# A change to a kernel

A Trainium2 kernel in Tile for eight cores. Each change is traced through the code before it is run; then its result is given, and at the end why.

## The reference

~~~python
import numpy as np
import jax
import jax.numpy as jnp
def _softmax(x, axis=-1):
    return jax.nn.softmax(x, axis=axis)
def _gelu(x):
    return jax.nn.gelu(x, approximate=True)
def _silu(x):
    return jax.nn.silu(x)
def _sigmoid(x):
    return jax.nn.sigmoid(x)
def _layernorm(x, axis=-1, eps=1e-5):
    m = jnp.mean(x, axis=axis, keepdims=True)
    v = jnp.var(x, axis=axis, keepdims=True)
    return (x - m) / jnp.sqrt(v + eps)
def _scatter_add(tgt, idx, src, axis=0):
    return tgt.at[idx].add(src)
def _segment_sum(src, seg, n):
    return jax.ops.segment_sum(src, seg, n)
kernel_name = 'mk_conv_preact_d1_conv_nhwc128_6d1b78'
def setup_float32(seed: int = 0):
    np.random.seed(seed)
    _w = jnp.asarray
    def _rec_inputs():
        import jax
        import jax.numpy as jnp
        _gk = jax.random.key(0)
        x = -0.000125 + 0.9999 * jax.random.normal(jax.random.fold_in(_gk, 1), (16, 64, 256, 128), jnp.float32)
        return x
    x = _rec_inputs()
    def _L0_conv_setup():
        import jax, jax.numpy as jnp
        import numpy as np
        NUM_HEAD = 2
        key = jax.random.key(0)
        k1, k2, k3 = jax.random.split(key, 3)
        B, G, L, C = (16, 64, 256, 128)
        x = jax.random.normal(k1, (B, G, L, C), dtype=jnp.float32)
        W_qkv = jax.random.normal(k2, (3 * C, C), dtype=jnp.float32) * C ** (-0.5)
        b_qkv = jax.random.normal(k3, (3 * C,), dtype=jnp.float32) * 0.02
        return {'x': x, 'W_qkv': W_qkv, 'b_qkv': b_qkv}
    _L0_conv_all = _L0_conv_setup()
    _L0_conv_in = {k: v for k, v in _L0_conv_all.items() if k in ('W_qkv', 'b_qkv', )}
    del _L0_conv_all
    return {
        "x": x,
        "L0_conv_W_qkv": _L0_conv_in["W_qkv"],
        "L0_conv_b_qkv": _L0_conv_in["b_qkv"],
    }
def reference_float32(x, L0_conv_W_qkv, L0_conv_b_qkv):
    import jax
    import jax.numpy as jnp
    def _L0_conv_ref(x, W_qkv, b_qkv):
        import jax, jax.numpy as jnp
        import numpy as np
        NUM_HEAD = 2
        B, G, L, C = x.shape
        H = NUM_HEAD
        c = C // H
        scale = C ** 0.5
        qkv = jnp.einsum('bglc,dc->bgld', x, W_qkv) + b_qkv
        qkv = qkv.reshape(B, G, L, 3, H, c).transpose(3, 0, 1, 4, 2, 5)
        q, k, v = (qkv[0], qkv[1], qkv[2])
        score = jnp.einsum('bghlc,bghmc->bghlm', q, k) / scale
        score = jax.nn.softmax(score, axis=-1)
        out = jnp.einsum('bghlm,bghmc->bghlc', score, v)
        out = out.transpose(0, 1, 3, 2, 4).reshape(B, G, L, C)
        return out
    def _gn(v, G=32, eps=1e-5):
        B_, H_, W_, C_ = v.shape
        g = v.reshape(B_, H_, W_, G, C_ // G)
        m = jnp.mean(g, axis=(1, 2, 4), keepdims=True)
        s = jnp.var(g, axis=(1, 2, 4), keepdims=True)
        return ((g - m) / jnp.sqrt(s + eps)).reshape(v.shape)
    def _ln_c(v, eps=1e-6):
        m = jnp.mean(v, axis=-1, keepdims=True)
        s = jnp.var(v, axis=-1, keepdims=True)
        return (v - m) / jnp.sqrt(s + eps)
    def _ln_t(v, eps=1e-5):
        m = jnp.mean(v, axis=-1, keepdims=True)
        s = jnp.var(v, axis=-1, keepdims=True)
        return (v - m) / jnp.sqrt(s + eps)
    def _to_tokens(v):
        B_, H_, W_, C_ = v.shape
        return v.reshape(B_, H_ * W_, C_)
    def _from_tokens(t, like):
        return t.reshape(like.shape)
    x = x + _L0_conv_ref(_gn(x), L0_conv_W_qkv, L0_conv_b_qkv)
    return x
_drawn_inputs = setup_float32
def setup_float32(seed=0):
    import zlib
    import numpy as np
    out = dict(_drawn_inputs(seed))
    spreads = {}
    factors = {}
    for name, (base, spread) in spreads.items():
        noise = np.random.default_rng([zlib.crc32(name.encode()), seed]).standard_normal(out[name].shape)
        drawn = base * np.exp(spread * noise) if base else spread * noise
        out[name] = jnp.asarray(drawn.astype(out[name].dtype))
    for name, factor in factors.items():
        out[name] = (out[name] * factor).astype(out[name].dtype)
    return out
def setup_inputs():
    return {k: jnp.asarray(v).astype(jnp.bfloat16) for k, v in setup_float32(0).items()}
def reference(**inputs):
    out = reference_float32(**{k: v.astype(jnp.float32) for k, v in inputs.items()})
    return jax.tree.map(lambda v: v.astype(jnp.bfloat16), out)
~~~

## The kernel

This version passes the check below.

~~~python
import concourse.bass as bass
import concourse.tile as tile
from concourse import mybir
from concourse.libnrt import PhysicalAddress, get_dma_mask_from_physical, logical_to_physical_core_id
from concourse.masks import make_identity
F32 = mybir.dt.float32
BF = mybir.dt.bfloat16
ALU = mybir.AluOpType
ACTF = mybir.ActivationFunctionType
AX = mybir.AxisListType
NC = 8
G8 = [list(range(NC))]
NBATCH = 16
GPC = 8
S = 3
V_BUFS = 3
N_UNITS = NBATCH * GPC // 2
rounds = [(0, 1), (1, 2), (2, 4)] + [(4 * b, 4 * b + 4) for b in range(1, NBATCH - 1)] + [(60, 62), (62, 63), (63, 64)]
round_of = {u: r for r, (lo, hi) in enumerate(rounds) for u in range(lo, hi)}
STAT_GROUPS = [[0], [1, 2], [3]] + [[b, b + 1] for b in range(4, NBATCH, 2)]
def input_shard_spec():
    return {}
def kernel(tc, ins, outs):
    nc = tc.nc
    x, W, bqkv = ins["x"], ins["L0_conv_W_qkv"], ins["L0_conv_b_qkv"]
    out = outs[0]
    B, G, L, C = x.shape
    scale = float(C) ** -0.5
    xv = x.rearrange("b g (p j) c -> b p g (j c)", j=2)
    ov = out.rearrange("b g (p j) c -> b p g (j c)", j=2)
    import contextlib
    with contextlib.ExitStack() as st:
        const = st.enter_context(tc.sbuf_pool(name="const", bufs=1))
        work = st.enter_context(tc.sbuf_pool(name="work", bufs=3))
        spool = st.enter_context(tc.sbuf_pool(name="spool", bufs=1))
        small = st.enter_context(tc.sbuf_pool(name="small", bufs=2))
        ps_s = st.enter_context(tc.psum_pool(name="ps_s", bufs=2))
        ps_o = st.enter_context(tc.psum_pool(name="ps_o", bufs=1))
        ps_a = st.enter_context(tc.psum_pool(name="ps_a", bufs=2))
        w_sb = const.tile([128, 3, 128], BF, name="w_sb")
        nc.scalar.dma_start(out=w_sb[:], in_=W.rearrange("(t d) c -> d t c", t=3))
        b_sb = const.tile([3, 128], BF, name="b_sb")
        nc.scalar.dma_start(out=b_sb[:], in_=bqkv.rearrange("(t d) -> t d", t=3))
        bv_row = const.tile([1, 128], BF, name="bv_row")
        nc.scalar.dma_start(out=bv_row[:], in_=bqkv[256:384].rearrange("(o d) -> o d", o=1))
        pid = nc.sync.snap(nc.sync.partition_id())
        g0 = nc.sync.snap(pid * GPC)
        xs = [const.tile([128, GPC, 256], BF, name=f"x{b}") for b in range(NBATCH)]
        for h in range(4):
            nc.sync.dma_start(out=xs[0][:, 2 * h:2 * h + 2, :], in_=xv[0][:, bass.ds(g0 + 2 * h, 2), :])
        is0 = nc.sync.snap(pid == 0)
        def load(b):
            nc.sync.dma_start(out=xs[b][:], in_=xv[b][:, bass.ds(g0, GPC), :])
        load(1)
        load(2)
        def gated_load(b):
            nc.vector.memset(xs[b][0:1, 0, 0:2], 0.0)
            load(b)
        warm = const.tile([128, 512], BF, name="warm")
        nc.vector.memset(warm[:], 0.0)
        ident = const.tile([128, 128], BF, name="ident")
        make_identity(nc, ident[:])
        identf = const.tile([128, 128], F32, name="identf")
        nc.vector.tensor_copy(identf[:], ident[:])
        blk = const.tile([128, 128], F32, name="blk")
        nc.vector.reduce_sum(
            blk[:, 0:32], ident[:].rearrange("p (g e) -> p g e", e=4), axis=AX.X)
        blk2 = const.tile([128, 32, 4], F32, name="blk2")
        nc.vector.tensor_copy(blk2[:], blk[:, 0:32].unsqueeze(2).to_broadcast([128, 32, 4]))
        n_el = float(4 * G * L)
        sel = const.tile([2 * NC, 2], F32, name="sel")
        nc.vector.reduce_sum(sel[:], identf[0:2 * NC, 0:2 * NC].rearrange("p (r t) -> p t r", t=2), axis=AX.X)
        nc.vector.tensor_scalar(sel[:], sel[:], 1.0 / n_el, None, op0=ALU.mult)
        ones_c = const.tile([128, 1], BF, name="ones_c")
        nc.vector.memset(ones_c[:], 1.0)
        ones_r = const.tile([1, 128], BF, name="ones_r")
        nc.vector.memset(ones_r[:], 1.0)
        mhalf = const.tile([128, 16], F32, name="mhalf")
        nc.gpsimd.memset(mhalf[:], -0.5)
        vbufs = []
        for i in range(V_BUFS):
            v = const.tile([128, 4, 2, 65], BF, name=f"v{i}")
            nc.gpsimd.memset(v[:, :, :, 64:65], 1.0)
            vbufs.append(v)
        wT = const.tile([128, 3, 128], BF, name="wT")
        bT = const.tile([128, 3], F32, name="bT")
        bv = const.tile([128, 128], F32, name="bv")
        def prepare_weights():
            pw = ps_a.tile([128, 1024], BF, name="pa", tag="pa")
            for t in range(3):
                nc.tensor.transpose(pw[:, t * 128:(t + 1) * 128], w_sb[:, t, :], ident[:])
            nc.vector.tensor_copy(wT[:].rearrange("p t d -> p (t d)"), pw[:, 0:384])
            pb = ps_a.tile([128, 1024], BF, name="pa", tag="pa")
            nc.tensor.transpose(pb[:, 0:3], b_sb[:], ident[0:3, 0:3])
            nc.vector.tensor_copy(bT[:], pb[:, 0:3])
            pbv = ps_a.tile([128, 512], F32, name="pa", tag="pa")
            nc.tensor.matmul(pbv[:, 0:128], lhsT=ones_r[:], rhs=bv_row[:], start=True, stop=True)
            nc.vector.tensor_copy(bv[:], pbv[:, 0:128])
        mv = const.tile([128, NBATCH, 2], F32, name="mv")
        acc = ps_o.tile([128, 2, 512], F32, name="acc")
        xt = acc[:].rearrange("p n f -> p (n f)").bitcast(BF).rearrange("p (n f) -> p n f", n=2)[:, :, 768:1024]
        SG = {}
        def gram_pe(gi, i):
            b = STAT_GROUPS[gi][i]
            pg = ps_a.tile([128, 512], F32, name="pa", tag="pa")
            n = GPC * 2
            for k in range(n):
                ch = xs[b][:, k // 2, (k % 2) * 128:(k % 2) * 128 + 128]
                nc.tensor.matmul(pg[:, 0:128], lhsT=ch, rhs=ch, start=(k == 0), stop=(k == n - 1), skip_group_check=True)
                nc.tensor.matmul(pg[:, 128:129], lhsT=ch, rhs=ones_c[:], start=False, stop=(k == n - 1), skip_group_check=True)
            SG["pg", b] = pg
        def gram_dve(gi, i):
            b = STAT_GROUPS[gi][i]
            pg = SG.pop(("pg", b))
            sm = small.tile([128, 2], F32, name="sm")
            dg = small.tile([128, 128], F32, name="dg")
            nc.vector.tensor_tensor(dg[:], pg[:, 0:128], identf[:], op=ALU.mult)
            nc.vector.tensor_copy(sm[:, 0:1], pg[:, 128:129])
            nc.vector.reduce_sum(sm[:, 1:2], dg[:], axis=AX.X)
            SG["sm", b] = sm
        def group_pe(gi, i):
            b = STAT_GROUPS[gi][i]
            pst = ps_a.tile([128, 512], F32, name="pa", tag="pa")
            nc.tensor.matmul(pst[0:2, 0:128], lhsT=SG.pop(("sm", b))[:], rhs=blk2[:].rearrange("p g e -> p (g e)"), start=True, stop=True)
            SG["pst", b] = pst
        def group_dve(gi, i):
            bs = STAT_GROUPS[gi]
            nb, b = len(bs), bs[i]
            if i == 0:
                SG["mine", gi] = spool.tile([2, nb, 128], F32, name=f"mine{gi}", tag=f"mine{nb}")
                SG["every", gi] = spool.tile([2 * NC, nb, 128], F32, name=f"every{gi}", tag=f"every{nb}")
            nc.vector.tensor_copy(SG["mine", gi][:, i, :], SG.pop(("pst", b))[0:2, 0:128])
        def send_stats(gi):
            mine, every = SG["mine", gi], SG["every", gi]
            with tc.collective(replica_groups=G8, shared_outs=[every[:]], sems=1, stream="stat") as cc:
                inc = cc.remote_dma_broadcast_einops(
                    every[:].rearrange("p n f -> p (n f)"), mine[:].rearrange("p n f -> p (n f)"),
                    remote_sem=cc.sems[0], repeat="R p f -> S (R p) f")
                cc.wait_inc(cc.sems[0], inc, acquire=[every[:]])
        def stats_pe(gi):
            every, bs = SG["every", gi], STAT_GROUPS[gi]
            pe = ps_a.tile([128, 512], F32, name="pa", tag="pa")
            for i in range(len(bs)):
                nc.tensor.matmul(pe[:, 2 * i:2 * i + 2], lhsT=every[:, i, :], rhs=sel[:], start=True, stop=True)
            SG["pe", gi] = pe
        def stats_fin(gi):
            bs = STAT_GROUPS[gi]
            nb = len(bs)
            m = small.tile([128, nb, 2], F32, name="m", tag=f"m{nb}")
            nc.vector.tensor_copy(m[:].rearrange("p n t -> p (n t)"), SG.pop(("pe", gi))[:, 0:2 * nb])
            eng = nc.gpsimd
            var = small.tile([128, nb], F32, name="var", tag=f"var{nb}")
            eng.tensor_tensor(var[:], m[:, :, 0], m[:, :, 0], op=ALU.mult)
            eng.tensor_tensor(var[:], m[:, :, 1], var[:], op=ALU.subtract)
            eng.tensor_scalar(var[:], var[:], 0.0, 1e-5, op0=ALU.max, op1=ALU.add)
            eng.tensor_tensor(mv[:, bs[0]:bs[0] + nb, 1], var[:], mhalf[:, 0:nb], op=ALU.pow)
            eng.tensor_copy(mv[:, bs[0]:bs[0] + nb, 0], m[:, :, 0])
        def gram(gi, i):
            for f in (gram_pe, gram_dve, group_pe, group_dve):
                f(gi, i)
        def finish_stats(gi):
            stats_pe(gi)
            stats_fin(gi)
        rz_all = const.tile([128, N_UNITS, 8], F32, name="rz_all")
        T = {}
        def tr(u):
            if u >= N_UNITS:
                return
            b, p = u // 4, u % 4
            for i in range(4):
                nc.tensor.transpose(xt[:, i // 2, (i % 2) * 128:(i % 2) * 128 + 128], xs[b][:, 2 * p + i // 2, (i % 2) * 128:(i % 2) * 128 + 128], ident[:])
        def norm(u):
            if u >= N_UNITS:
                return
            b = u // 4
            xn = work.tile([128, 512], BF, name="xn")
            nc.vector.tensor_scalar(xn[:].rearrange("p (n f) -> p n f", n=2), xt, mv[:, b, 0:1], mv[:, b, 1:2], op0=ALU.subtract, op1=ALU.mult)
            T["xn", u] = xn
        def k_pe(u):
            if u >= N_UNITS:
                return
            pk = ps_a.tile([128, 512], F32, name="pa", tag="pa")
            nc.tensor.matmul(pk[:], lhsT=wT[:, 1, :], rhs=T["xn", u][:], start=True, stop=True)
            T["pk", u] = pk
        def q_pe(u):
            if u >= N_UNITS:
                return
            pq = ps_a.tile([128, 512], F32, name="pa", tag="pa")
            nc.tensor.matmul(pq[:], lhsT=wT[:, 0, :], rhs=T["xn", u][:], start=True, stop=True)
            T["pq", u] = pq
        def k_act(u):
            if u >= N_UNITS:
                return
            k = work.tile([128, 512], BF, name="k")
            nc.scalar.activation(k[:], T.pop(("pk", u))[:], ACTF.Identity, bias=bT[:, 1:2])
            T["k", u] = k
        def q_dve(u):
            if u >= N_UNITS:
                return
            q = work.tile([128, 512], BF, name="q")
            nc.vector.tensor_scalar(q[:], T.pop(("pq", u))[:], bT[:, 0:1], None, op0=ALU.add)
            T["q", u] = q
        def v_pe(u):
            if u >= N_UNITS:
                return
            xn = T.pop(("xn", u))
            pv = ps_a.tile([128, 512], F32, name="pa", tag="pa")
            for i in range(4):
                nc.tensor.matmul(pv[:, i * 128:(i + 1) * 128], lhsT=xn[:, i * 128:(i + 1) * 128], rhs=wT[:, 2, :], start=True, stop=True)
            T["pv", u] = pv
        def v_dve(u):
            if u >= N_UNITS:
                return
            v = vbufs[u % V_BUFS]
            nc.vector.tensor_tensor(
                v[:, :, :, 0:64], T.pop(("pv", u))[:].rearrange("p (i h c) -> p i h c", i=4, h=2),
                bv[:].rearrange("p (o h c) -> p o h c", o=1, h=2).to_broadcast([128, 4, 2, 64]), op=ALU.add)
        def score(u, n):
            if u >= N_UNITS:
                return
            q, k = T["q", u], T["k", u]
            s = ps_s.tile([128, 2, 2, 256], F32, name="s")
            for m in range(2):
                for h in range(2):
                    nc.tensor.matmul(
                        s[:, h, m, :], lhsT=k[h * 64:h * 64 + 64, n * 256 + m * 128:n * 256 + m * 128 + 128],
                        rhs=q[h * 64:h * 64 + 64, n * 256:n * 256 + 256], start=True, stop=True)
            T["s", u, n] = s
        def expo(u, n):
            if u >= N_UNITS:
                return
            p = work.tile([128, 2, 2, 256], BF, name="p", bufs=4)
            nc.scalar.activation(p[:], T.pop(("s", u, n))[:], ACTF.Exp, scale=scale)
            T["p", u, n] = p
        def attend(u, n):
            if not 0 <= u < N_UNITS:
                return
            p, v = T.pop(("p", u, n)), vbufs[u % V_BUFS]
            for j in range(2):
                for h in range(2):
                    g = j * 2 + h
                    for m in range(2):
                        nc.tensor.matmul(
                            acc[:, n, g * 65:g * 65 + 65], lhsT=p[:, h, m, j * 128:j * 128 + 128],
                            rhs=v[:, n * 2 + m, h, :], start=(m == 0), stop=(m == 1))
        ov4 = acc[:, :, 0:260].rearrange("p n (g e) -> p n g e", e=65)
        def rz_of(u):
            return rz_all[:, u, :].rearrange("p (n g o) -> p n g o", n=2, o=1)
        def recip(u):
            if 0 <= u < N_UNITS:
                nc.vector.reciprocal(rz_of(u), ov4[:, :, :, 64:65])
        def divide(u):
            if 0 <= u < N_UNITS:
                t = work.tile([128, 2, 4, 64], F32, name="t", bufs=4)
                nc.vector.tensor_tensor(t[:], ov4[:, :, :, 0:64], rz_of(u).to_broadcast([128, 2, 4, 64]), op=ALU.mult)
                T["t", u] = t
        def residual(u):
            if not 0 <= u < N_UNITS:
                return
            b, pr = u // 4, u % 4
            r = round_of[u]
            lo = rounds[r][0]
            if u == lo:
                T["ot", r] = work.tile([128, GPC * 256], BF, name="ot")
            o_t = T["ot", r]
            nc.gpsimd.tensor_tensor(
                o_t[:, (u - lo) * 512:(u - lo + 1) * 512], T.pop(("t", u))[:].rearrange("p n g c -> p (n g c)"),
                xs[b][:, 2 * pr:2 * pr + 2, :].rearrange("p n f -> p (n f)"), op=ALU.add)
            if u == rounds[r][1] - 1:
                send_round(r, T.pop(("ot", r)))
        recv = [[const.tile([128, GPC * 256], BF, name=f"recv{s}_{k}") for k in range(NC - 1)] for s in range(S)]
        piggy = {}
        def send_round(r, o_t):
            lo, hi = rounds[r]
            gi = piggy.get(r)
            stat = [SG["every", gi][:]] if gi is not None else []
            b, p0, w = lo // 4, lo % 4, (hi - lo) * 512
            rs = recv[r % S]
            with tc.collective(replica_groups=G8, shared_outs=[t[:] for t in rs] + stat, sems=1 + len(stat), alternate_barrier_sems=True) as cc:
                if stat:
                    mine, every = SG["mine", gi], SG["every", gi]
                    inc = cc.remote_dma_broadcast_einops(
                        every[:].rearrange("p n f -> p (n f)"), mine[:].rearrange("p n f -> p (n f)"),
                        remote_sem=cc.sems[1], repeat="R p f -> S (R p) f")
                    cc.wait_inc(cc.sems[1], inc, acquire=stat)
                for arm in tc.SwitchCoreId([mybir.EngineType.Pool], n=128):
                    rank = arm.logical % NC
                    if rank == 0:
                        cc.wait_entry_barrier(synchronizes=[t[:] for t in rs])
                        n = 0
                        for lg in range(1, NC):
                            src = logical_to_physical_core_id(arm.logical + lg, 0, trn_type="TRN2")
                            n += bin(get_dma_mask_from_physical(src, arm.pa.phys)).count("1")
                        cc.wait_inc(cc.sems[0], n, acquire=[t[:] for t in rs])
                    else:
                        root = logical_to_physical_core_id(arm.logical - rank, 0, trn_type="TRN2")
                        mask = get_dma_mask_from_physical(arm.pa.phys, root)
                        cc.remote_dma(rs[rank - 1][:, 0:w], o_t[:, 0:w], remote_sem=cc.sems[0],
                                      pid=PhysicalAddress.from_phys(root).pnc, routing_id=arm.pa.rid, dma_engine_mask=mask)
            ng = 2 * (hi - lo)
            step = min(ng, 4)
            for k in range(NC):
                src = (o_t if k == 0 else rs[k - 1])[:, 0:w].rearrange("p (n f) -> p n f", f=256)
                gs = k * GPC + 2 * p0
                for i in range(0, ng, step):
                    nc.sync.dma_start(out=ov[b][:, gs + i:gs + i + step, :], in_=src[:, i:i + step, :], cond=is0)
        ET = mybir.EngineType
        pe_todo, dve_todo, end_todo = {}, {}, {}
        def plan(gi, grams, r, fin):
            for i, at in enumerate(grams):
                pe_todo.setdefault(at, []).append(lambda i=i: gram_pe(gi, i))
                dve_todo.setdefault(at, []).append(lambda i=i: gram_dve(gi, i))
                pe_todo.setdefault(at + 1, []).insert(0, lambda i=i: group_pe(gi, i))
                dve_todo.setdefault(at + 1, []).insert(0, lambda i=i: group_dve(gi, i))
            piggy[r] = gi
            pe_todo.setdefault(fin, []).insert(0, lambda: stats_pe(gi))
            dve_todo.setdefault(fin, []).insert(0, lambda: stats_fin(gi))
        plan(2, [2], 2, 7)
        plan(3, [5, 6], 3, 12)
        plan(4, [9, 10], 4, 18)
        plan(5, [15, 17], 6, 26)
        plan(6, [22, 25], 8, 34)
        plan(7, [30, 33], 10, 42)
        plan(8, [38, 41], 12, 50)
        loads = {u: u + 5 for u in range(6, NBATCH - 5)}
        def warm_up(n):
            wp = ps_s.tile([128, 2, 2, 256], F32, name="s")
            for _ in range(n):
                nc.tensor.matmul(wp[:, 0, :, :].rearrange("p m l -> p (m l)"), lhsT=warm[:, 0:128], rhs=warm[:], start=True, stop=True)
        with tc.manual_schedule(engines={ET.PE, ET.Activation, ET.DVE, ET.Pool}):
            warm_up(10)
            gram_pe(0, 0)
            warm_up(2)
            gram_dve(0, 0)
            group_pe(0, 0)
            group_dve(0, 0)
            send_stats(0)
            for b in range(3, 7):
                gated_load(b)
            prepare_weights()
            tr(0)
            gram_pe(1, 0)
            gram_dve(1, 0)
            warm_up(2)
            group_pe(1, 0)
            gram_pe(1, 1)
            group_dve(1, 0)
            gram_dve(1, 1)
            warm_up(2)
            group_pe(1, 1)
            group_dve(1, 1)
            warm_up(2)
            finish_stats(0)
            send_stats(1)
            warm_up(4)
            norm(0)
            for b in range(7, 11):
                gated_load(b)
            k_pe(0)
            q_pe(0)
            k_act(0)
            tr(1)
            q_dve(0)
            norm(1)
            score(0, 0)
            v_pe(0)
            tr(2)
            v_dve(0)
            k_pe(1)
            q_pe(1)
            k_act(1)
            norm(2)
            q_dve(1)
            tr(3)
            for u in range(N_UNITS + 1):
                if u == 1:
                    finish_stats(1)
                if u in loads:
                    gated_load(loads[u])
                attend(u - 1, 1)
                k_pe(u + 2)
                score(u, 1)
                q_pe(u + 2)
                expo(u, 0)
                recip(u - 1)
                norm(u + 3)
                divide(u - 1)
                residual(u - 1)
                k_act(u + 2)
                q_dve(u + 2)
                score(u + 1, 0)
                v_pe(u + 1)
                tr(u + 4)
                v_dve(u + 1)
                attend(u, 0)
                expo(u, 1)
                for todo in (pe_todo, dve_todo, end_todo):
                    for f in todo.get(u, ()):
                        f()
~~~

## The check

Each version is built for the chip and then run in the instruction-level simulator with its race detector on. The run must end, and the outputs must be finite and agree with the reference within bounds. A version can fail by a data race, a semaphore race, a deadlock, NaN or inf, wrong values, a read of memory that it has not written, or a refusal by the build. The simulator fills memory that was never written with NaN and refuses most reads of bytes that still belong to an earlier tile. Tile gives a tile its slot at its first write; tiles of one tag take their slots in the order in which the code first writes them, while other ready work may be reordered; a deadlock over slots is found when the kernel is built.

## Change 1, to the kernel above

~~~diff
--- before.py
+++ after.py
@@ -71,6 +71,8 @@
         sel = const.tile([2 * NC, 2], F32, name="sel")
         nc.vector.reduce_sum(sel[:], identf[0:2 * NC, 0:2 * NC].rearrange("p (r t) -> p t r", t=2), axis=AX.X)
         nc.vector.tensor_scalar(sel[:], sel[:], 1.0 / n_el, None, op0=ALU.mult)
+        diag = const.tile([128, 64], F32, name="diag")
+        nc.vector.tensor_tensor(diag[:], identf[:, 0:64], identf[:, 64:128], op=ALU.add)
         ones_c = const.tile([128, 1], BF, name="ones_c")
         nc.vector.memset(ones_c[:], 1.0)
         ones_r = const.tile([1, 128], BF, name="ones_r")
@@ -100,36 +102,36 @@
         acc = ps_o.tile([128, 2, 512], F32, name="acc")
         xt = acc[:].rearrange("p n f -> p (n f)").bitcast(BF).rearrange("p (n f) -> p n f", n=2)[:, :, 768:1024]
         SG = {}
-        def gram_pe(gi, i):
-            b = STAT_GROUPS[gi][i]
-            pg = ps_a.tile([128, 512], F32, name="pa", tag="pa")
-            n = GPC * 2
+        group_of = {b: gi for gi, bs in enumerate(STAT_GROUPS) for b in bs}
+        def gram_pe(b, h):
+            n = GPC
             for k in range(n):
-                ch = xs[b][:, k // 2, (k % 2) * 128:(k % 2) * 128 + 128]
-                nc.tensor.matmul(pg[:, 0:128], lhsT=ch, rhs=ch, start=(k == 0), stop=(k == n - 1), skip_group_check=True)
-                nc.tensor.matmul(pg[:, 128:129], lhsT=ch, rhs=ones_c[:], start=False, stop=(k == n - 1), skip_group_check=True)
-            SG["pg", b] = pg
-        def gram_dve(gi, i):
-            b = STAT_GROUPS[gi][i]
-            pg = SG.pop(("pg", b))
-            sm = small.tile([128, 2], F32, name="sm")
-            dg = small.tile([128, 128], F32, name="dg")
-            nc.vector.tensor_tensor(dg[:], pg[:, 0:128], identf[:], op=ALU.mult)
-            nc.vector.tensor_copy(sm[:, 0:1], pg[:, 128:129])
+                kk = h * n + k
+                ch = xs[b][:, kk // 2, (kk % 2) * 128:(kk % 2) * 128 + 128]
+                for e in range(2):
+                    half = ch[:, e * 64:e * 64 + 64]
+                    nc.tensor.matmul(acc[e * 64:e * 64 + 64, h, 260:324], lhsT=half, rhs=half, start=(k == 0), stop=(k == n - 1), skip_group_check=True)
+                nc.tensor.matmul(acc[:, h, 324:325], lhsT=ch, rhs=ones_c[:], start=False, stop=(k == n - 1), skip_group_check=True)
+        def gram_dve(b, h):
+            sm = small.tile([128, 2], F32, name="sm", bufs=4)
+            dg = small.tile([128, 64], F32, name="dg")
+            nc.vector.tensor_tensor(dg[:], acc[:, h, 260:324], diag[:], op=ALU.mult)
+            nc.vector.tensor_copy(sm[:, 0:1], acc[:, h, 324:325])
             nc.vector.reduce_sum(sm[:, 1:2], dg[:], axis=AX.X)
-            SG["sm", b] = sm
-        def group_pe(gi, i):
-            b = STAT_GROUPS[gi][i]
-            pst = ps_a.tile([128, 512], F32, name="pa", tag="pa")
-            nc.tensor.matmul(pst[0:2, 0:128], lhsT=SG.pop(("sm", b))[:], rhs=blk2[:].rearrange("p g e -> p (g e)"), start=True, stop=True)
-            SG["pst", b] = pst
-        def group_dve(gi, i):
+            SG["sm", b, h] = sm
+        def group_pe(b):
+            sms = [SG.pop(("sm", b, h)) for h in range(2)]
+            for e in range(2):
+                for h in range(2):
+                    nc.tensor.matmul(acc[0:2, e, 260:324], lhsT=sms[h][:], rhs=blk2[:].rearrange("p g e -> p (g e)")[:, e * 64:e * 64 + 64], start=(h == 0), stop=(h == 1))
+        def group_dve(b):
+            gi = group_of[b]
             bs = STAT_GROUPS[gi]
-            nb, b = len(bs), bs[i]
+            nb, i = len(bs), bs.index(b)
             if i == 0:
                 SG["mine", gi] = spool.tile([2, nb, 128], F32, name=f"mine{gi}", tag=f"mine{nb}")
                 SG["every", gi] = spool.tile([2 * NC, nb, 128], F32, name=f"every{gi}", tag=f"every{nb}")
-            nc.vector.tensor_copy(SG["mine", gi][:, i, :], SG.pop(("pst", b))[0:2, 0:128])
+            nc.vector.tensor_copy(SG["mine", gi][:, i, :].rearrange("p (e f) -> p e f", e=2), acc[0:2, :, 260:324])
         def send_stats(gi):
             mine, every = SG["mine", gi], SG["every", gi]
             with tc.collective(replica_groups=G8, shared_outs=[every[:]], sems=1, stream="stat") as cc:
@@ -139,15 +141,13 @@
                 cc.wait_inc(cc.sems[0], inc, acquire=[every[:]])
         def stats_pe(gi):
             every, bs = SG["every", gi], STAT_GROUPS[gi]
-            pe = ps_a.tile([128, 512], F32, name="pa", tag="pa")
             for i in range(len(bs)):
-                nc.tensor.matmul(pe[:, 2 * i:2 * i + 2], lhsT=every[:, i, :], rhs=sel[:], start=True, stop=True)
-            SG["pe", gi] = pe
+                nc.tensor.matmul(acc[:, 1, 330 + 2 * i:332 + 2 * i], lhsT=every[:, i, :], rhs=sel[:], start=True, stop=True)
         def stats_fin(gi):
             bs = STAT_GROUPS[gi]
             nb = len(bs)
             m = small.tile([128, nb, 2], F32, name="m", tag=f"m{nb}")
-            nc.vector.tensor_copy(m[:].rearrange("p n t -> p (n t)"), SG.pop(("pe", gi))[:, 0:2 * nb])
+            nc.vector.tensor_copy(m[:].rearrange("p n t -> p (n t)"), acc[:, 1, 330:330 + 2 * nb])
             eng = nc.gpsimd
             var = small.tile([128, nb], F32, name="var", tag=f"var{nb}")
             eng.tensor_tensor(var[:], m[:, :, 0], m[:, :, 0], op=ALU.mult)
@@ -155,9 +155,6 @@
             eng.tensor_scalar(var[:], var[:], 0.0, 1e-5, op0=ALU.max, op1=ALU.add)
             eng.tensor_tensor(mv[:, bs[0]:bs[0] + nb, 1], var[:], mhalf[:, 0:nb], op=ALU.pow)
             eng.tensor_copy(mv[:, bs[0]:bs[0] + nb, 0], m[:, :, 0])
-        def gram(gi, i):
-            for f in (gram_pe, gram_dve, group_pe, group_dve):
-                f(gi, i)
         def finish_stats(gi):
             stats_pe(gi)
             stats_fin(gi)
@@ -306,22 +303,25 @@
                     nc.sync.dma_start(out=ov[b][:, gs + i:gs + i + step, :], in_=src[:, i:i + step, :], cond=is0)
         ET = mybir.EngineType
         pe_todo, dve_todo, end_todo = {}, {}, {}
-        def plan(gi, grams, r, fin):
-            for i, at in enumerate(grams):
-                pe_todo.setdefault(at, []).append(lambda i=i: gram_pe(gi, i))
-                dve_todo.setdefault(at, []).append(lambda i=i: gram_dve(gi, i))
-                pe_todo.setdefault(at + 1, []).insert(0, lambda i=i: group_pe(gi, i))
-                dve_todo.setdefault(at + 1, []).insert(0, lambda i=i: group_dve(gi, i))
+        def at(todo, u, f, *args):
+            todo.setdefault(u, []).append(lambda: f(*args))
+        def plan(gi, halves, r, fin):
             piggy[r] = gi
-            pe_todo.setdefault(fin, []).insert(0, lambda: stats_pe(gi))
-            dve_todo.setdefault(fin, []).insert(0, lambda: stats_fin(gi))
-        plan(2, [2], 2, 7)
-        plan(3, [5, 6], 3, 12)
-        plan(4, [9, 10], 4, 18)
-        plan(5, [15, 17], 6, 26)
-        plan(6, [22, 25], 8, 34)
-        plan(7, [30, 33], 10, 42)
-        plan(8, [38, 41], 12, 50)
+            for b, (h0, h1) in zip(STAT_GROUPS[gi], halves):
+                for h, u in enumerate((h0, h1)):
+                    at(pe_todo, u, gram_pe, b, h)
+                    at(dve_todo, u + 1, gram_dve, b, h)
+                at(end_todo, h1 + 1, group_pe, b)
+                at(end_todo, h1 + 2, group_dve, b)
+            at(end_todo, fin, stats_pe, gi)
+            at(end_todo, fin, stats_fin, gi)
+        plan(2, [(0, 1)], 2, 7)
+        plan(3, [(2, 3), (4, 5)], 3, 11)
+        plan(4, [(6, 7), (8, 9)], 4, 18)
+        plan(5, [(12, 14), (16, 18)], 7, 27)
+        plan(6, [(20, 22), (24, 26)], 9, 35)
+        plan(7, [(28, 30), (32, 34)], 11, 43)
+        plan(8, [(36, 38), (40, 42)], 13, 51)
         loads = {u: u + 5 for u in range(6, NBATCH - 5)}
         def warm_up(n):
             wp = ps_s.tile([128, 2, 2, 256], F32, name="s")
@@ -330,25 +330,31 @@
         with tc.manual_schedule(engines={ET.PE, ET.Activation, ET.DVE, ET.Pool}):
             warm_up(10)
             gram_pe(0, 0)
+            gram_pe(0, 1)
             warm_up(2)
             gram_dve(0, 0)
-            group_pe(0, 0)
-            group_dve(0, 0)
+            gram_dve(0, 1)
+            group_pe(0)
+            group_dve(0)
             send_stats(0)
             for b in range(3, 7):
                 gated_load(b)
             prepare_weights()
             tr(0)
             gram_pe(1, 0)
+            gram_pe(1, 1)
             gram_dve(1, 0)
-            warm_up(2)
-            group_pe(1, 0)
-            gram_pe(1, 1)
-            group_dve(1, 0)
             gram_dve(1, 1)
             warm_up(2)
-            group_pe(1, 1)
-            group_dve(1, 1)
+            group_pe(1)
+            group_dve(1)
+            gram_pe(2, 0)
+            gram_pe(2, 1)
+            gram_dve(2, 0)
+            gram_dve(2, 1)
+            warm_up(2)
+            group_pe(2)
+            group_dve(2)
             warm_up(2)
             finish_stats(0)
             send_stats(1)
~~~

### Trace

1. The diff, in order.
 - New `diag` [128,64] F32, the sum of two column halves of `identf`.
 - `gram_pe(b, h)` now handles 8 chunks and writes `acc[.., h, 260:325]`, not a `pa` tile.
 - `gram_dve` reads those columns into `sm` (bufs=4) and `dg` [128,64].
 - `group_pe(b)` writes `acc[0:2, e, 260:324]` for e=0,1, and `group_dve(b)` copies both into `mine`.
 - `stats_pe`/`stats_fin` use `acc[:, 1, 330:..]`. `gram` is removed.
 - `plan` spreads the work over `pe_todo`, `dve_todo`, `end_todo`, with new numbers.
 - The prologue computes batches 0, 1, 2 in halves.

2. Space in `acc`. Each n is one 2 KiB bank of 512 F32. `attend` uses 0:260. `xt` is bf16 768:1024, so F32 384:512. The new columns 260:325 and 330:334 overlap neither, and nothing grows in PSUM.

3. Is the accumulation in `gram_pe` sound? At k=0 the e=0 matmul starts partitions 0-63 and the e=1 matmul 64-127, so the bits of the whole bank h are cleared on all four quadrants. Column 324 with `start=False` then overwrites at k=0 and adds for k=1..7. The Trainium skill's PSUM page says a start clears bits, not data, over bank × written quadrants, so finished `attend` sums and `xt` data stay. No other matmul falls between the eight trips, since they are one call on PE. This closes.

4. Operand legality and values. The e=1 output starts at partition 64, a column tile position, with K=128 in both, so no second row tile is involved. `diag` row p holds a one at column p mod 64, which selects the diagonal of both 64-blocks. The operands of `diag` are both in SBUF from partition 0, and `identf` is written above it. `group_pe` splits `blk2` by 64 columns, and `mine` [2,128] viewed as (e f) matches `acc[0:2, :, 260:324]` [2,2,64]. Closed.

5. Prologue. Batch 0: both halves, both reads, `group_pe(0)`, `group_dve(0)`, in order. Batch 1: halves, reads, `group_pe(1)`, `group_dve(1)`, and only then `gram_pe(2, 0)`. Each value is read before its columns are rewritten. `finish_stats(0)` follows `group_dve(2)` and uses columns 330:332. Clean.

6. Does the loop keep the same order? Per trip the code runs `for todo in (pe_todo, dve_todo, end_todo)`. Entries from `plan`:
 - `plan(2, [(0, 1)], ..)`, b=3: `gram_pe(3,0)` pe 0, `gram_dve(3,0)` dve 1, `gram_pe(3,1)` pe 1, `gram_dve(3,1)` dve 2, `group_pe(3)` end 2, `group_dve(3)` end 3.
 - `plan(3, [(2, 3), (4, 5)], ..)`, b=4: `gram_pe(4,0)` pe 2, `gram_dve(4,0)` dve 3, `gram_pe(4,1)` pe 3, then `group_pe(4)` end 4.

7. Trip u=2 by hand: `gram_pe(4,0)` writes `acc[:, 0, 260:325]`; `gram_dve(3,1)` reads bank 1; `group_pe(3)` writes `acc[0:2, 0, 260:324]` and `acc[0:2, 1, 260:324]`. So rows 0 and 1 of batch 4's half 0 are overwritten before `gram_dve(4,0)` reads them at u=3. Batch 4's group 0 gets a wrong sum of squares, about 14336 rather than 8192 per core.

8. Trip u=3: `gram_pe(4,1)` writes `acc[:, 1, 260:325]` first; then `gram_dve(4,0)`; then `group_dve(3)` at the end reads `acc[0:2, :, 260:324]`. Its e=1 half is no longer `group_pe(3)`'s result but rows 0 and 1 of batch 4's Gram block. Could a dependency save the order? The bands `engines={ET.PE, ET.Activation, ET.DVE, ET.Pool}` keep the written order, and Tile orders accesses by that same order, so the read is made to follow the overwrite. This is not a race; it is a well-ordered wrong read.

9. What value results? For channels 64-127 of batch 3, "sum" becomes G[0,j] and "sum of squares" becomes G[1,j]. With about 1024 samples per half and unit normal data, off-diagonal entries are about ±32, where 8192 is due. Over eight cores the sum is about ±90, divided by `n_el` = 4·64·256 = 65536, about ±0.0014. `stats_fin` clamps at 0 and adds 1e-5, then raises to -0.5: rstd is 316 for the negative ones and roughly 25 to 40 for the others, instead of 1.

10. Where does it go? `piggy[2]=2` sends this `mine` at u=4 (`residual(3)`), `stats_fin(2)` runs at u=7, and `norm(12)` at u=9 uses it. With half of the channels at 27 even in the mild case, q and k have size near 19, a score product near 361·8, times `scale` 0.088, near 255. `expo` applies `ACTF.Exp` with no maximum subtracted, and exp overflows above about 88, so `p` holds inf. Then `attend` sums inf with signed `v`, the denominator is inf, its reciprocal 0, and 0·inf in `divide` is NaN.

11. Is it confined to b=3? `plan(5, [(12, 14), (16, 18)], ..)`: `group_pe(8)` end 15, `group_dve(8)` end 16, but `gram_pe(9,0)` pe 16 rewrites bank 0 first. So channels 0-63 of batch 8 fail alike. In `plan(8, [(36, 38), (40, 42)], ..)`, `group_dve(14)` end 40 follows `gram_pe(15,0)` pe 40. The last batch, 15, has no successor and is clean.

12. Remaining places. `every` slots (bufs=1, tag by nb): gi=4 is first written in round 4 at u=12, after `stats_pe(3)` at end 11; gi=5 at u=24, after fin 18; gi=8 at u=48, after fin 43. `mine` for gi=3 is complete at end 7 and sent at u=8. `stats_fin(8)` at 51 precedes `norm(56)` at u=53. At most two `sm` of four wait for `group_pe`. No cycle appears.

13. Weighing: steps 8 to 10 are certain on every schedule, as order is fixed by the written code. Step 7 alone might give only small value errors, but step 8 drives exp past its range. The forecast is inf in `p` and NaN in the outputs of batch 3; merely wrong finite values are the lesser alternative.

Verdict before the run: it produces NaN or inf (chance of passing: 3 in 100).

### Result

The version produced NaN or inf.

~~~text
concourse.bass_interp.WorkerFailure: Worker process crashed during simulation: 1 (exit code 1), 2 (exit code 1), 3 (exit code 1), 4 (exit code 1), 5 (exit code 1), 6 (exit code 1), 7 (exit code 1), 8 (exit code 1)
Worker 1 raised bass_rust.NonfiniteError: dt.float32@s_2118_set:[[1024, 128], [1, 1024]]_acted has 64942 nonfinite elements, 49.54681396484375%
(The other workers' errors are in this exception's `raised`, and on stderr.)
~~~

## Trying a fix

Steps 8 to 10 found it: batch 3's statistics are overwritten, and Exp over `s_2118` in worker 1 overflows, likely on the positive scores, 64942 elements or 49.5 percent. The repair finishes `group_dve` before the next `gram_pe`, at the trips of step 11 too.

~~~diff
--- before.py
+++ after.py
@@ -310,8 +310,8 @@
             for b, (h0, h1) in zip(STAT_GROUPS[gi], halves):
                 for h, u in enumerate((h0, h1)):
-                    at(pe_todo, u, gram_pe, b, h)
+                    at(end_todo, u, gram_pe, b, h)
                     at(dve_todo, u + 1, gram_dve, b, h)
                 at(end_todo, h1 + 1, group_pe, b)
-                at(end_todo, h1 + 2, group_dve, b)
+                at(end_todo, h1 + 1, group_dve, b)
             at(end_todo, fin, stats_pe, gi)
             at(end_todo, fin, stats_fin, gi)
@@ -319,8 +319,8 @@
         plan(3, [(2, 3), (4, 5)], 3, 11)
         plan(4, [(6, 7), (8, 9)], 4, 18)
-        plan(5, [(12, 14), (16, 18)], 7, 27)
-        plan(6, [(20, 22), (24, 26)], 9, 35)
-        plan(7, [(28, 30), (32, 34)], 11, 43)
-        plan(8, [(36, 38), (40, 42)], 13, 51)
+        plan(5, [(12, 14), (16, 18)], 6, 27)
+        plan(6, [(20, 22), (24, 26)], 8, 35)
+        plan(7, [(28, 30), (32, 34)], 10, 43)
+        plan(8, [(36, 38), (40, 42)], 12, 51)
         loads = {u: u + 5 for u in range(6, NBATCH - 5)}
         def warm_up(n):
~~~

Each trip now runs `gram_dve(b, 1)`, `group_pe(b)`, `group_dve(b)`, then the next `gram_pe`. The earlier `group_dve(10)` at trip 23 would meet the single `mine2` slot before its send at 24, so the sends move to trips 20, 28, 36 and 44, each after its last `group_dve` and the previous `stats_pe`. No memory is added. A hidden second fault in a PSUM operand or collective is the remaining risk. Chance of passing: 87 in 100.

The patched version passed the check.

The run confirms that nothing nonfinite remains and that the bounds hold; the patched version was not run on a chip. The patch cures the fault. It gives up the trip between `group_pe` and `group_dve`, and the later sends of groups 5 to 8. "Each trip now runs" is too wide: the sequence fits the trips `h1 + 1`, and the next `gram_pe` is in them for batches 3 to 6. The moved sends were not tested alone.

## Why change 1 failed

The rule comes from the code: `acc[:, h, 260:325]` holds Gram half h from its `gram_pe` until its `gram_dve`, in the loop one trip later, and `acc[0:2, :, 260:324]` holds the group sums from `group_pe` until `group_dve`; nothing else may write those elements in between. Before the change, each result had its own `pa` tile, whose slot was not reused before its last read.

On a chip (not run) the written order gives the same overwritten sums, so this is real harm and not a checker objection.

The trace in hindsight. The forecast was right and its cause is the real one; step 8 decided it, with steps 9 and 10 giving the overflow. The counts in steps 7, 10 and 12 recompute: 0+8192+1024+1024+4096 = 14336, 361·8·0.088 near 255, and the trips of rounds 2, 4, 7 and 13.

Step 9 is false in "roughly 25 to 40 for the others": channel 65 receives G[1,1], 8192/65536 = 0.125, rstd about 2.8, and small positive sums run from 40 up towards 316.

The result fits an exp that really overflows, rather than leaving finite wrong values. The NaN of `divide` in step 10 was never reached, since the run stopped at the activation. The second fault, step 7's overwritten Gram half, is also absent from the patched version, where `group_pe` and `group_dve` of one batch both come before the next batch's first `gram_pe`.

To carry over. When scratch results move from their own pool tiles into shared columns of one long-lived PSUM tile, list for each trip every write and its last read in program order, across neighbouring batches too, because nothing then protects a value held over a trip.
